# Rescheduling of the layer-norm statistics, shift and apply steps over the attention units, with the ScalarE apply split in two

A Trainium2 kernel in raw Bass, reviewed for correctness before it was run.

## The reference

~~~python
import numpy as np
import jax
import jax.numpy as jnp
def _softmax(x, axis=-1):
    return jax.nn.softmax(x, axis=axis)
def _gelu(x):
    return jax.nn.gelu(x, approximate=True)
def _silu(x):
    return jax.nn.silu(x)
def _sigmoid(x):
    return jax.nn.sigmoid(x)
def _layernorm(x, axis=-1, eps=1e-05):
    m = jnp.mean(x, axis=axis, keepdims=True)
    v = jnp.var(x, axis=axis, keepdims=True)
    return (x - m) / jnp.sqrt(v + eps)
def _scatter_add(tgt, idx, src, axis=0):
    return tgt.at[idx].add(src)
def _segment_sum(src, seg, n):
    return jax.ops.segment_sum(src, seg, n)
kernel_name = 'mk_seq_preln_d1_jaxref_r8_ccb9d7'
def setup_inputs(seed: int=0):
    np.random.seed(seed)
    _w = jnp.asarray
    def _L0_attn_setup():
        import jax, jax.numpy as jnp
        import numpy as np
        B, S, D = (2, 512, 256)
        H, HKV, DH = (16, 4, 128)
        CHUNK = 64
        GROUPS = H // HKV
        def _alibi_slopes(n_heads):
            i = jnp.arange(1, n_heads + 1, dtype=jnp.float32)
            return jnp.exp2(-8.0 * i / n_heads)
        def _rope(x):
            s, d = (x.shape[2], x.shape[3])
            inv_freq = 1.0 / 10000.0 ** (jnp.arange(0, d, 2, dtype=jnp.float32) / d)
            freqs = jnp.arange(s, dtype=jnp.float32)[:, None] * inv_freq[None, :]
            cos = jnp.concatenate([jnp.cos(freqs), jnp.cos(freqs)], axis=-1)
            sin = jnp.concatenate([jnp.sin(freqs), jnp.sin(freqs)], axis=-1)
            x1, x2 = (x[..., :d // 2], x[..., d // 2:])
            rot = jnp.concatenate([-x2, x1], axis=-1)
            return x * cos[None, None] + rot * sin[None, None]
        def _lightning_attn(q, k, v):
            b, h, s, dh = q.shape
            nc = s // CHUNK
            lam = _alibi_slopes(h)
            r = jnp.arange(CHUNK, dtype=jnp.float32)
            diff = r[:, None] - r[None, :]
            diag = jnp.where(diff >= 0, jnp.exp(-lam[:, None, None] * diff), 0.0)
            q_dec = jnp.exp(-lam[:, None] * (r + 1.0))
            k_dec = jnp.exp(-lam[:, None] * (CHUNK - 1.0 - r))
            blk = jnp.exp(-lam * CHUNK)
            qc = q.reshape(b, h, nc, CHUNK, dh).transpose(2, 0, 1, 3, 4)
            kc = k.reshape(b, h, nc, CHUNK, dh).transpose(2, 0, 1, 3, 4)
            vc = v.reshape(b, h, nc, CHUNK, dh).transpose(2, 0, 1, 3, 4)
            def step(kv, inp):
                qi, ki, vi = inp
                scores = jnp.einsum('bhid,bhjd->bhij', qi, ki) * diag[None]
                o_intra = jnp.einsum('bhij,bhje->bhie', scores, vi)
                o_inter = jnp.einsum('bhid,bhde->bhie', qi * q_dec[None, :, :, None], kv)
                kv = blk[None, :, None, None] * kv + jnp.einsum('bhjd,bhje->bhde', ki * k_dec[None, :, :, None], vi)
                return (kv, o_intra + o_inter)
            kv0 = jnp.zeros((b, h, dh, dh), q.dtype)
            _, o = jax.lax.scan(step, kv0, (qc, kc, vc))
            return o.transpose(1, 2, 0, 3, 4).reshape(b, h, s, dh)
        key = jax.random.key(seed)
        ks = jax.random.split(key, 5)
        sc = 0.02
        return {'x': jax.random.normal(ks[0], (B, S, D), jnp.float32), 'wq': jax.random.normal(ks[1], (H * DH, D), jnp.float32) * sc, 'wk': jax.random.normal(ks[2], (HKV * DH, D), jnp.float32) * sc, 'wv': jax.random.normal(ks[3], (HKV * DH, D), jnp.float32) * sc, 'wo': jax.random.normal(ks[4], (D, H * DH), jnp.float32) * sc}
    _L0_attn_in = _L0_attn_setup()
    def _L0_ffn_setup():
        import jax, jax.numpy as jnp
        import numpy as np
        B, S, D, H = (4, 256, 256, 1024)
        def fwht(x):
            orig_shape = x.shape
            n = orig_shape[-1]
            x = x.reshape(-1, n)
            h = 1
            while h < n:
                xb = x.reshape(-1, n // (2 * h), 2, h)
                a = xb[:, :, 0, :]
                b = xb[:, :, 1, :]
                x = jnp.stack([a + b, a - b], axis=2).reshape(-1, n)
                h *= 2
            scale = jnp.asarray(1.0 / np.sqrt(n), dtype=x.dtype)
            return (x * scale).reshape(orig_shape)
        key = jax.random.key(seed)
        kx, k1, k2, k3 = jax.random.split(key, 4)
        x = jax.random.normal(kx, (B, S, D), dtype=jnp.float32)
        W1 = jax.random.normal(k1, (H, D), dtype=jnp.float32) * (1.0 / np.sqrt(D))
        W2 = jax.random.normal(k2, (D, H), dtype=jnp.float32) * (1.0 / np.sqrt(H))
        W3 = jax.random.normal(k3, (H, D), dtype=jnp.float32) * (1.0 / np.sqrt(D))
        return {'x': x, 'W1': W1, 'W2': W2, 'W3': W3}
    _L0_ffn_in = _L0_ffn_setup()
    _d = {'L0_attn_x': _L0_attn_in['x'], 'L0_attn_wq': _L0_attn_in['wq'], 'L0_attn_wk': _L0_attn_in['wk'], 'L0_attn_wv': _L0_attn_in['wv'], 'L0_attn_wo': _L0_attn_in['wo'], 'L0_ffn_W1': _L0_ffn_in['W1'], 'L0_ffn_W2': _L0_ffn_in['W2'], 'L0_ffn_W3': _L0_ffn_in['W3']}
    _x0 = _d['L0_attn_x']
    _d['L0_attn_x'] = jax.random.normal(jax.random.fold_in(jax.random.key(seed), 1), (4, 256, 256), dtype=_x0.dtype)
    del _x0
    return _d
def reference(L0_attn_x, L0_attn_wq, L0_attn_wk, L0_attn_wv, L0_attn_wo, L0_ffn_W1, L0_ffn_W2, L0_ffn_W3):
    def _L0_attn_ref(x, wq, wk, wv, wo):
        import jax, jax.numpy as jnp
        import numpy as np
        B, S, D = (2, 512, 256)
        H, HKV, DH = (16, 4, 128)
        CHUNK = 64
        GROUPS = H // HKV
        def _alibi_slopes(n_heads):
            i = jnp.arange(1, n_heads + 1, dtype=jnp.float32)
            return jnp.exp2(-8.0 * i / n_heads)
        def _rope(x):
            s, d = (x.shape[2], x.shape[3])
            inv_freq = 1.0 / 10000.0 ** (jnp.arange(0, d, 2, dtype=jnp.float32) / d)
            freqs = jnp.arange(s, dtype=jnp.float32)[:, None] * inv_freq[None, :]
            cos = jnp.concatenate([jnp.cos(freqs), jnp.cos(freqs)], axis=-1)
            sin = jnp.concatenate([jnp.sin(freqs), jnp.sin(freqs)], axis=-1)
            x1, x2 = (x[..., :d // 2], x[..., d // 2:])
            rot = jnp.concatenate([-x2, x1], axis=-1)
            return x * cos[None, None] + rot * sin[None, None]
        def _lightning_attn(q, k, v):
            b, h, s, dh = q.shape
            nc = s // CHUNK
            lam = _alibi_slopes(h)
            r = jnp.arange(CHUNK, dtype=jnp.float32)
            diff = r[:, None] - r[None, :]
            diag = jnp.where(diff >= 0, jnp.exp(-lam[:, None, None] * diff), 0.0)
            q_dec = jnp.exp(-lam[:, None] * (r + 1.0))
            k_dec = jnp.exp(-lam[:, None] * (CHUNK - 1.0 - r))
            blk = jnp.exp(-lam * CHUNK)
            qc = q.reshape(b, h, nc, CHUNK, dh).transpose(2, 0, 1, 3, 4)
            kc = k.reshape(b, h, nc, CHUNK, dh).transpose(2, 0, 1, 3, 4)
            vc = v.reshape(b, h, nc, CHUNK, dh).transpose(2, 0, 1, 3, 4)
            def step(kv, inp):
                qi, ki, vi = inp
                scores = jnp.einsum('bhid,bhjd->bhij', qi, ki) * diag[None]
                o_intra = jnp.einsum('bhij,bhje->bhie', scores, vi)
                o_inter = jnp.einsum('bhid,bhde->bhie', qi * q_dec[None, :, :, None], kv)
                kv = blk[None, :, None, None] * kv + jnp.einsum('bhjd,bhje->bhde', ki * k_dec[None, :, :, None], vi)
                return (kv, o_intra + o_inter)
            kv0 = jnp.zeros((b, h, dh, dh), q.dtype)
            _, o = jax.lax.scan(step, kv0, (qc, kc, vc))
            return o.transpose(1, 2, 0, 3, 4).reshape(b, h, s, dh)
        b, s, _ = x.shape
        q = jnp.einsum('bsd,ed->bse', x, wq).reshape(b, s, H, DH).transpose(0, 2, 1, 3)
        k = jnp.einsum('bsd,ed->bse', x, wk).reshape(b, s, HKV, DH).transpose(0, 2, 1, 3)
        v = jnp.einsum('bsd,ed->bse', x, wv).reshape(b, s, HKV, DH).transpose(0, 2, 1, 3)
        q = _rope(q)
        k = _rope(k)
        k = jnp.repeat(k, GROUPS, axis=1)
        v = jnp.repeat(v, GROUPS, axis=1)
        o = _lightning_attn(q, k, v)
        o = o.transpose(0, 2, 1, 3).reshape(b, s, H * DH)
        return jnp.einsum('bse,de->bsd', o, wo)
    def _L0_ffn_ref(x, W1, W2, W3):
        import jax, jax.numpy as jnp
        import numpy as np
        B, S, D, H = (4, 256, 256, 1024)
        def fwht(x):
            orig_shape = x.shape
            n = orig_shape[-1]
            x = x.reshape(-1, n)
            h = 1
            while h < n:
                xb = x.reshape(-1, n // (2 * h), 2, h)
                a = xb[:, :, 0, :]
                b = xb[:, :, 1, :]
                x = jnp.stack([a + b, a - b], axis=2).reshape(-1, n)
                h *= 2
            scale = jnp.asarray(1.0 / np.sqrt(n), dtype=x.dtype)
            return (x * scale).reshape(orig_shape)
        up_gate = jnp.einsum('bsd,hd->bsh', x, W1)
        up_lin = jnp.einsum('bsd,hd->bsh', x, W3)
        hidden = jax.nn.silu(up_gate) * up_lin
        hidden = fwht(hidden)
        out = jnp.einsum('bsh,dh->bsd', hidden, W2)
        return out
    x = L0_attn_x
    x = x + _L0_attn_ref(_layernorm(x, axis=-1), L0_attn_wq, L0_attn_wk, L0_attn_wv, L0_attn_wo)
    x = x + _L0_ffn_ref(_layernorm(x, axis=-1), L0_ffn_W1, L0_ffn_W2, L0_ffn_W3)
    return x
_drawn_inputs = setup_inputs
def setup_inputs(seed=0):
    import zlib
    import numpy as np
    out = dict(_drawn_inputs(seed))
    spreads = {}
    factors = {}
    for name, (base, spread) in spreads.items():
        noise = np.random.default_rng([zlib.crc32(name.encode()), seed]).standard_normal(out[name].shape)
        drawn = base * np.exp(spread * noise) if base else spread * noise
        out[name] = jnp.asarray(drawn.astype(out[name].dtype))
    for name, factor in factors.items():
        out[name] = (out[name] * factor).astype(out[name].dtype)
    return out
~~~

## The kernel before

This version passed the check below.

Parts that the change does not touch are left out, as marked.

~~~python
from contextlib import ExitStack
import numpy as np
import concourse.bass as bass
from concourse import mybir
F32 = mybir.dt.float32
F32R = mybir.dt.float32r
ALU = mybir.AluOpType
ACT = mybir.ActivationFunctionType
P = 128
D = 256
KD = D // P
SEQ = 256
NSEQ = 4
HALVES = 2
TOK = NSEQ * SEQ // HALVES
BH = TOK // SEQ
TT = TOK // P
HEADS = 16
KVH = 4
PAIRS = HEADS // 2
PPG = PAIRS // KVH
HID = 1024
HT = HID // P
EPS = 1e-5
UNITS = HALVES * PAIRS
CH = 1024
AT_K, AT_V, AT_Q, AT_O = 0, CH, 2 * CH, 6 * CH
W_COLS = 10 * CH
AT_W2 = AT_K
AT_FF = AT_Q
CHUNKS = [("wv", 0, AT_V), ("wq", 0, AT_Q), ("wk", 0, AT_K), ("wq", 1, AT_Q + CH), ("wo", 0, AT_O),
          ("wq", 2, AT_Q + 2 * CH), ("wo", 1, AT_O + CH), ("wq", 3, AT_Q + 3 * CH), ("wo", 2, AT_O + 2 * CH),
          ("wo", 3, AT_O + 3 * CH),
          ("w1", 0, AT_FF), ("w3", 0, AT_FF + CH), ("w1", 1, AT_FF + 2 * CH), ("w3", 1, AT_FF + 3 * CH),
          ("w2", 0, AT_W2), ("w2", 1, AT_W2 + CH)]
CHUNK_NO = {(w, i): n for n, (w, i, _) in enumerate(CHUNKS)}
SLOTS = 3
FIRST_CHUNKS = 5
FIRST = ((2, 0, D), (1, 0, D), (1, D, 2 * D))
FIRST_OF = {n: at for n, _, at in FIRST}
WARM_FIRST, WARM_NEXT = 13, 1
LOW_ON_DVE = (0, 3, 5, 7)
START = [("X", 0, k) for k in range(KD)] + [("K", 0, 0), ("Q", 0, 0), ("Q", 0, 1), ("V", 0, 0), ("V", 0, 1), ("V", 0, 2), ("V", 0, 3), ("Q", 0, 2), ("Q", 0, 3)]
def queries(u):
    c, p = divmod(u + 2, PAIRS)
    return [("Q", c, 2 * p), ("Q", c, 2 * p + 1)] if u + 2 < UNITS else []
def key(u):
    c, p = divmod(u + 2, PAIRS)
    return [("K", c, p // PPG)] if u + 2 < UNITS and p % PPG == 0 else []
def values(u):
    return [("V", 1, t) for t in range(TT)] if u == PAIRS else []
def turned(u):
    c, p = divmod(u, PAIRS)
    return [("X", c + 1, k) for k in range(KD)] if p == PAIRS - 3 else []
def unit_chunk(u):
    if u < PAIRS:
        return FIRST_CHUNKS + u if FIRST_CHUNKS + u < CHUNK_NO[("w1", 0)] else None
    return {9: CHUNK_NO[("w1", 0)], 11: CHUNK_NO[("w3", 0)],
            12: CHUNK_NO[("w1", 1)], 13: CHUNK_NO[("w3", 1)]}.get(u)
LIN = START + [i for u in range(UNITS) for i in values(u)[:2] + queries(u) + values(u)[2:] + key(u) + turned(u)]
LIN_NO = {item: n for n, item in enumerate(LIN)}
ROPE = [i for i in LIN if i[0] in "KQ"]
ROPE_NO = {item: n for n, item in enumerate(ROPE)}
V_NO = {item: n for n, item in enumerate(i for i in LIN if i[0] == "V")}
X_NO = {item: n for n, item in enumerate(i for i in LIN if i[0] == "X")}
SUM_ON_DVE = (0, 1, 2, 3)
ROPE_LOW_ON_DVE = (0, 1, 2, 3)
S_FIRST0, S_SECOND, S_FIRST1 = range(3)
S_OF_SEQ = (S_FIRST0, S_FIRST1)
W2_TILES = 4
def build(nc, x, wk, wv, wq, wo, w1, w3, w2, cos, sin, decay, ident, hadamard, out):
    dram = {"wk": wk, "wv": wv, "wq": wq, "wo": wo, "w1": w1, "w3": w3, "w2": w2}
    with ExitStack() as ctx:
        def sb(name, shape, dt=F32):
            return ctx.enter_context(nc.sbuf_tensor(name, shape, dt))
        def sem(name):
            return ctx.enter_context(nc.semaphore(name))
        w_hi = sb("w_hi", [P, W_COLS], F32R)
        w_lo = sb("w_lo", [P, W_COLS], F32R)
        w_raw = sb("w_raw", [P, SLOTS, CH])
        x_sb = sb("x_sb", [P, HALVES * TT, D])
        xn = sb("xn", [P, TT, D])
        xt_hi = sb("xt_hi", [P, KD, TOK], F32R)
        xt_lo = sb("xt_lo", [P, KD, TOK], F32R)
        k_hi = sb("k_hi", [P, 2, TOK], F32R)
        k_lo = sb("k_lo", [P, 2, TOK], F32R)
        v_hid = sb("v_hid", [P, 2, TT * KVH * P], F32R)
        q_hid = sb("q_hid", [P, 2, 2 * 2 * TOK], F32R)
        rope_a = sb("rope_a", [P, 2, TOK])
        rope_b = sb("rope_b", [P, 2, TOK])
        qk = sb("qk", [P, 2, TOK])
        p_hi = sb("p_hi", [P, 3, TOK], F32R)
        p_lo = sb("p_lo", [P, 3, TOK], F32R)
        o_hi = sb("o_hi", [P, BH, 2, SEQ], F32R)
        o_lo = sb("o_lo", [P, BH, 2, SEQ], F32R)
        cos_sb = sb("cos_sb", [P, SEQ])
        sin_sb = sb("sin_sb", [P, SEQ])
        decay_sb = sb("decay_sb", [P, HEADS, SEQ])
        ident_sb = sb("ident_sb", [P, P])
        had_raw = sb("had_raw", [P, P])
        had = sb("had", [P, P], F32R)
        stats = sb("stats", [P, TT, 6])
        mean_var = sb("mean_var", [P, TT, 2])
        var_eps = sb("var_eps", [P, TT])
        rstd = sb("rstd", [P, TT])
        shift = sb("shift", [P, TT])
        minus_half = sb("minus_half", [P, TT])
        bank = [ctx.enter_context(nc.psum_tensor(f"bank{i}", [P, 512], F32)) for i in range(8)]
        s_bank = bank[2:5]
        o_bank = bank[5]
        y_bank = bank[6:8]
        up_bank = (bank[0:2], bank[2:4])
        t_bank = bank[4:6]
        down_bank = (bank[6], bank[7], bank[4], bank[5])
        v_hi = v_hid[:, 0, :].rearrange("p (t g e) -> p t g e", t=TT, g=KVH)
        v_lo = v_hid[:, 1, :].rearrange("p (t g e) -> p t g e", t=TT, g=KVH)
        q_hi = q_hid[:, 0, :].rearrange("p (s h t) -> p s h t", s=2, h=2)
        q_lo = q_hid[:, 1, :].rearrange("p (s h t) -> p s h t", s=2, h=2)
        hid_hi = v_hid[:, :, :].rearrange("p a (h t) -> p (a h) t", t=TOK)
        hid_lo = q_hid[:, :, :].rearrange("p a (h t) -> p (a h) t", t=TOK)
        xn_flat = xn[:, :, :].rearrange("p t d -> p (t d)")
        x_loaded = [sem(f"x_loaded{i}") for i in range(NSEQ)]
        ident_loaded, tables_loaded = sem("ident_loaded"), sem("tables_loaded")
        first_loaded = [sem(f"first_loaded{i}") for i in range(len(FIRST))]
        first_hi, first_lo = sem("first_hi"), sem("first_lo")
        decay_loaded = [sem(f"decay_loaded{i}") for i in range(4)]
        had_loaded = sem("had_loaded")
        w_loaded = [sem(f"w_loaded{s}") for s in range(SLOTS)]
        stored, zeroed = sem("stored"), sem("zeroed")
        w_hi_done, had_done = sem("w_hi_done"), sem("had_done")
        w_lo_dve, w_lo_pool = sem("w_lo_dve"), sem("w_lo_pool")
        stats_done, mv_done, eps_done = sem("stats_done"), sem("mv_done"), sem("eps_done")
        half_set, rstd_done = sem("half_set"), sem("rstd_done")
        xn_dve, xn_act = sem("xn_dve"), sem("xn_act")
        shift_done = sem("shift_done")
# ... lines 136 to 169 left out
        def lin_bank(n):
            return bank[n] if n < len(bank) else bank[n % 2]
        def rope_dst(item):
            kind, _, n = item
            if kind == "K":
                return k_hi[:, n % 2, :], k_lo[:, n % 2, :]
            return q_hi[:, n // 2 % 2, n % 2, :], q_lo[:, n // 2 % 2, n % 2, :]
        def w2_part(w, m):
            return w[:, AT_W2 + m * 512:AT_W2 + (m + 1) * 512]
        def w2_tile(w, h):
            return w[:, AT_W2:AT_W2 + 2 * CH].rearrange("p (c a d) -> p c a d", c=2, a=HT)[:, :, h, :]
        @block.sync
        def _(sp):
# ... lines 183 to 186 left out
            def load_chunk(n):
                if n >= SLOTS:
                    wait_low_weights(sp, n - SLOTS)
                w, i, _ = CHUNKS[n]
                a = FIRST_OF.get(n, 0)
                sp.dma_start(w_raw[:, n % SLOTS, a:], dram[w][i][:, a:]).then_inc(w_loaded[n % SLOTS], 16)
            def load_x(i):
# ... lines 194 to 223 left out
        def _(pe):
            def product(o, a_hi, a_lo, b_hi, b_lo, first, last, shared=False):
                pe.matmul(o, a_hi, b_hi, start=first, stop=False, skip_group_check=shared)
                pe.matmul(o, a_hi, b_lo, start=False, stop=False, skip_group_check=shared)
                return pe.matmul(o, a_lo, b_hi, start=False, stop=last, skip_group_check=shared)
            def lin_wait(item):
                n = LIN_NO[item]
                if n >= len(bank):
                    pe.wait_ge(lin_free, (n - 2 if n >= len(bank) + 2 else n - len(bank)) + 1)
                return lin_bank(n)
            def transpose_norm(dst, full, i, k):
                for t in range(TT):
# ... lines 236 to 298 left out
            def scores(u, s):
                c, p = divmod(u, PAIRS)
                ks, qs = p // PPG % 2, p % 2
                needed = max(ROPE_NO[("Q", c, 2 * p + 1)], ROPE_NO[("K", c, p // PPG)])
# ... lines 303 to 319 left out
            def attend(u, b):
                c, p = divmod(u, PAIRS)
                g = p // PPG
                pe.wait_ge(p_lo_done, 3 * u + (S_FIRST1 if b else S_SECOND) + 1)
# ... lines 324 to 333 left out
            def project_out(u, b):
                c, p = divmod(u, PAIRS)
                pe.wait_ge(o_lo_done, 2 * u + b + 1)
                wait_low_weights(pe, CHUNK_NO[("wo", p // 2)])
                if c and p == 0:
                    pe.wait_ge(x2_done, BH * (c - 1) + b + 1)
                for h in range(2):
                    w = slice(AT_O + (2 * p + h) * D, AT_O + (2 * p + h + 1) * D)
                    for t in range(2):
                        a = slice(t * P, (t + 1) * P)
                        last = product(y_bank[b][:, t * D:(t + 1) * D], o_hi[:, b, h, a], o_lo[:, b, h, a],
                                       w_hi[:, w], w_lo[:, w], p == 0 and h == 0 and t == 0,
                                       p == PAIRS - 1 and h == 1 and t == 1, shared=True)
                if p == PAIRS - 1:
                    last.then_inc(y_full, 1)
            def up(c, h):
# ... lines 350 to 366 left out
            def transform(m):
# ... lines 368 to 376 left out
                pe.matmul(t_bank[m % 2][:], had[:], w2_part(w_lo, m), start=False, stop=True).then_inc(t_full, 1)
            def down(c, h, tiles):
                pe.wait_ge(hid_lo_done, c * HT + h + 1)
                for t in tiles:
                    if h == 0 and c:
                        pe.wait_ge(out_done, t + 1)
# ... lines 383 to 442 left out
            for k in range(KD):
                pe.wait_ge(t_free, W2_TILES - KD + k + 1)
                transpose_norm(t_bank[k], t_full, 3, k)
            for tiles in ((0, 1), (2, 3)):
                for h in range(HT):
                    down(0, h, tiles)
            for h in range(HT + 3):
                if h < HT:
# ... lines 451 to 454 left out
        def _(act):
# ... lines 456 to 460 left out
            def high_weights(n):
                _, _, at = CHUNKS[n]
                a = FIRST_OF.get(n, 0)
                act.wait_ge(w_loaded[n % SLOTS], 16 * (n // SLOTS + 1))
                if n >= CHUNK_NO[("w1", 0)]:
# ... lines 466 to 472 left out
            def high_x_first(b):
                n = LIN_NO[("X", 0, b)]
                act.wait_ge(lin_full, n + 1)
                act.activation(xt_hi[:, :, b * SEQ:(b + 1) * SEQ], lin_bank(n)[:].rearrange("p (k t) -> p k t", k=KD),
                               ACT.Copy).then_inc(x_hi_done, 1)
            def norm_apply(i, tiles):
                half = i % HALVES
                act.wait_ge(shift_done, i + 1)
                if i:
                    act.wait_ge(lin_full, LIN_NO[("X", i - 1, KD - 1)] + 1)
                for t in tiles:
                    act.activation(xn[:, t, :], x_sb[:, half * TT + t, :], ACT.Identity, bias=shift[:, t:t + 1],
                                   scale=rstd[:, t:t + 1]).then_inc(xn_act, 1)
# ... lines 486 to 499 left out
                r = ROPE_NO[item]
                wait_rope_sum(act, r)
                act.activation(rope_dst(item)[0], qk[:, r % 2, :], ACT.Copy).then_inc(rope_hi, 1)
            def high_p(u, s):
                n = 3 * u + s
                act.wait_ge(mask_done, n + 1)
                if u:
                    act.wait_ge(o_full, 2 * u - (s == S_FIRST0))
                act.activation(p_hi[:, s, :], s_bank[s][:], ACT.Copy).then_inc(p_hi_done, 1)
            def high_o(u, b):
                act.wait_ge(o_full, 2 * u + b + 1)
                act.activation(o_hi[:, b, :, :].rearrange("p h t -> p (h t)"), o_bank[:],
                               ACT.Copy).then_inc(o_hi_done, 1)
            def silu(n):
                act.wait_ge(up_full, n + 1)
                if n >= 2:
                    act.wait_ge(hid_done, n - 1)
                act.activation(rope_a[:, n % 2, :], up_bank[n % 2][0][:], ACT.Silu).then_inc(silu_done, 1)
            def high_hid(n):
                act.wait_ge(hid_done, n + 1)
                if n < 4:
                    act.wait_ge(o_full, 2 * UNITS - 1 + n // 2)
                act.activation(hid_hi[:, n % HT, :], rope_b[:, n % 2, :], ACT.Copy).then_inc(hid_hi_done, 1)
            def high_w2(dc):
                _, _, at = CHUNKS[CHUNK_NO[("w2", dc)]]
                act.wait_ge(fly_done, 3 * (dc + 1))
                act.activation(w_hi[:, at:at + CH], xn_flat, ACT.Copy).then_inc(w2_hi_done, 1)
            def high_t(m):
                act.wait_ge(t_full, m + 1)
                dst = w2_part(w_hi, m) if m < W2_TILES else xt_hi[:, m - W2_TILES, :]
                act.activation(dst, t_bank[m % 2][:], ACT.Copy).then_inc(t_hi_done, 1)
            def fill(*lists):
                for items in lists:
                    for item in items:
                        if item[0] == "X":
                            high_x(*item[1:])
                        elif item[0] == "V":
                            high_v(*item[1:])
                        else:
                            swap(item)
            act.dma_start(ident_sb[:], ident).then_inc(ident_loaded, 16)
            act.dma_start(x_sb[:, 2:4, :], x[1]).then_inc(x_loaded[1], 16)
            high_first(0)
            high_first(1)
            high_x_first(0)
            norm_apply(0, (3,))
            high_first(2)
            high_x_first(1)
            high_weights(0)
            high_weights(1)
            swap(("K", 0, 0))
            swap(("Q", 0, 0))
            high_rope(("K", 0, 0))
            swap(("Q", 0, 1))
            high_rope(("Q", 0, 0))
            high_v(0, 0)
            high_rope(("Q", 0, 1))
            high_weights(2)
            high_v(0, 1)
            high_v(0, 2)
            high_v(0, 3)
            swap(("Q", 0, 2))
            high_weights(3)
            high_p(0, S_FIRST0)
            high_p(0, S_SECOND)
            swap(("Q", 0, 3))
            high_rope(("Q", 0, 2))
            high_rope(("Q", 0, 3))
            high_weights(4)
            for u in range(UNITS):
                if u:
                    before = queries(u - 1)
                    fill(key(u - 1) + turned(u - 1))
                    for item in before[:1]:
                        high_rope(item)
                    high_p(u, S_FIRST0)
                    for item in before[1:]:
                        high_rope(item)
                    high_o(u - 1, 1)
                    high_p(u, S_SECOND)
                fill(values(u)[:2] + queries(u)[:1])
                for item in key(u - 1) if u else []:
                    high_rope(item)
                fill(queries(u)[1:])
                high_p(u, S_FIRST1)
                if u in (UNITS - 2, UNITS - 1):
                    silu(u - UNITS + 2)
                fill(values(u)[2:3])
                high_o(u, 0)
                fill(values(u)[3:])
                if unit_chunk(u) is not None:
                    high_weights(unit_chunk(u))
                if u % PAIRS == 4:
                    norm_apply(u // PAIRS + 1, range(TT))
            high_hid(0)
            high_hid(1)
            high_w2(0)
            silu(2)
            high_o(UNITS - 1, 1)
            high_hid(2)
            act.wait_ge(had_loaded, 16)
            act.activation(had[:], had_raw[:], ACT.Copy).then_inc(had_done, 1)
            silu(3)
            high_hid(3)
            high_w2(1)
            for n in range(4, HALVES * HT):
                silu(n)
                if n == 6:
                    high_t(2)
                    high_t(3)
                high_hid(n)
                if n == 4:
                    high_t(0)
                    high_t(1)
                if n == 7:
                    high_t(4)
                    high_t(5)
            for n in (5, 7):
                act.wait_ge(out_done, n + 1)
                act.dma_start(out[n], x_sb[:, n, :]).then_inc(stored, 16)
        @block.gpsimd
        def _(pool):
            def inverse_deviation(n, t):
                pool.wait_ge(eps_done, n + 1)
                pool.tensor_tensor(rstd[:, t], var_eps[:, t], minus_half[:, t], ALU.pow).then_inc(rstd_done, 1)
            def rope_add(item):
                r = ROPE_NO[item]
                pool.wait_ge(rope_parts, r + 1)
                if r >= 2:
                    wait_rope_low(pool, r - 2)
                pool.tensor_tensor(qk[:, r % 2, :], rope_a[:, r % 2, :], rope_b[:, r % 2, :],
                                   ALU.add).then_inc(rope_sum_pool, 1)
            def low_rope(item):
                r = ROPE_NO[item]
                hi, lo = rope_dst(item)
                pool.wait_ge(rope_hi, r + 1)
                pool.tensor_tensor(lo, qk[:, r % 2, :], hi.bitcast(F32), ALU.subtract).then_inc(rope_lo_pool, 1)
            def low_weights(n):
                _, _, at = CHUNKS[n]
                a = FIRST_OF.get(n, 0)
                pool.wait_ge(w_hi_done, n + 1)
                pool.tensor_tensor(w_lo[:, at + a:at + CH], w_raw[:, n % SLOTS, a:],
                                   w_hi[:, at + a:at + CH].bitcast(F32), ALU.subtract).then_inc(w_lo_pool, 1)
            def butterfly(dc, step):
                n = CHUNK_NO[("w2", dc)]
                if step:
                    pool.wait_ge(fly_done, 3 * dc + step)
                else:
                    pool.wait_ge(w_loaded[n % SLOTS], 16 * (n // SLOTS + 1))
                    if dc:
                        pool.wait_ge(w2_lo_done, dc)
                    else:
                        pool.wait_ge(lin_full, LIN_NO[("X", 2, KD - 1)] + 1)
                src, dst = w_raw[:, n % SLOTS, :], xn_flat
                if step == 1:
                    src, dst = dst, src
                s, d = (a.rearrange("p (m two r) -> p m two r", m=1 << step, two=2) for a in (src, dst))
                pool.tensor_tensor(d[:, :, 0, :], s[:, :, 0, :], s[:, :, 1, :], ALU.add)
                pool.tensor_tensor(d[:, :, 1, :], s[:, :, 0, :], s[:, :, 1, :], ALU.subtract).then_inc(fly_done, 1)
            pool.memset(minus_half[:], -0.5).then_inc(half_set, 1)
            pool.memset(o_hi[:, 0, :, :].bitcast(F32), 0.0).then_inc(zeroed, 1)
            pool.wait_ge(half_set, 1)
            inverse_deviation(0, slice(0, 2))
            inverse_deviation(1, slice(2, TT))
            low_weights(1)
            low_weights(2)
            rope_add(("Q", 0, 3))
            low_rope(("Q", 0, 3))
            low_weights(4)
            for u in range(UNITS):
                if u:
                    before = queries(u - 1)
                    for item in before[:1]:
                        low_rope(item)
                    if u % PAIRS == 3:
                        inverse_deviation(u // PAIRS + 2, slice(0, TT))
                    for item in key(u - 1):
                        rope_add(item)
                    for item in before[1:] + key(u - 1):
                        low_rope(item)
                for item in queries(u):
                    rope_add(item)
                if unit_chunk(u) is not None and unit_chunk(u) not in LOW_ON_DVE:
                    low_weights(unit_chunk(u))
                if u >= UNITS - 2:
                    for step in range(3):
                        butterfly(u - UNITS + 2, step)
            inverse_deviation(4, slice(0, TT))
        @block.vector
        def _(dve):
            def tile_stats(i, t):
                half = i % HALVES
                if i >= HALVES:
                    dve.wait_ge(x2_done, BH * half + t // 2 + 1)
                else:
                    dve.wait_ge(x_loaded[BH * half + t // 2], 16)
                if i:
                    dve.wait_ge(mv_done, TT * i)
                dve.bn_stats(stats[:, t, :], x_sb[:, half * TT + t, :]).then_inc(stats_done, 1)
            def tile_mean(i, t):
                dve.wait_ge(stats_done, TT * i + t + 1)
                dve.bn_aggr(mean_var[:, t, :], stats[:, t, :]).then_inc(mv_done, 1)
            def add_eps(i, t):
                dve.wait_ge(mv_done, TT * i + t.stop)
                dve.tensor_scalar(var_eps[:, t], mean_var[:, t, 1], EPS, None, ALU.add).then_inc(eps_done, 1)
            def norm_variance(i):
                for t in range(TT):
                    tile_mean(i, t)
                add_eps(i, slice(0, TT))
            def norm_shift(i, t):
                dve.wait_ge(rstd_done, i + 2)
                if i:
                    dve.wait_ge(xn_act, 1 + TT * (i - 1))
                dve.scalar_tensor_tensor(shift[:, t], mean_var[:, t, 0], -1.0, rstd[:, t], ALU.mult,
                                         ALU.mult).then_inc(shift_done, 1)
            def norm_apply(i, tiles):
                half = i % HALVES
                dve.wait_ge(rstd_done, i + 2 if i or tiles[0] >= 2 else 1)
                if i:
                    dve.wait_ge(lin_full, LIN_NO[("X", i - 1, KD - 1)] + 1)
                if i == 3:
                    dve.wait_ge(w2_lo_done, 2)
                for t in tiles:
                    dve.tensor_scalar(xn[:, t, :], x_sb[:, half * TT + t, :], mean_var[:, t, 0:1], rstd[:, t:t + 1],
                                      ALU.subtract, ALU.mult).then_inc(xn_dve, 1)
            def low_first(i):
                n, a, b = FIRST[i]
                at = CHUNKS[n][2]
                dve.wait_ge(first_hi, i + 1)
                dve.tensor_tensor(w_lo[:, at + a:at + b], w_raw[:, n % SLOTS, a:b],
                                  w_hi[:, at + a:at + b].bitcast(F32), ALU.subtract).then_inc(first_lo, 1)
            def low_weights(n):
                _, _, at = CHUNKS[n]
                dve.wait_ge(w_hi_done, n + 1)
                dve.tensor_tensor(w_lo[:, at:at + CH], w_raw[:, n % SLOTS, :], w_hi[:, at:at + CH].bitcast(F32),
                                  ALU.subtract).then_inc(w_lo_dve, 1)
            def low_x(i, k):
                n = LIN_NO[("X", i, k)]
                dve.wait_ge(x_hi_done, X_NO[("X", i, k)] + 1)
                dve.tensor_tensor(xt_lo[:, k, :], lin_bank(n)[:], xt_hi[:, k, :].bitcast(F32),
                                  ALU.subtract).then_inc(lin_free, 1)
            def low_x_first(b):
                n = LIN_NO[("X", 0, b)]
                i = slice(b * SEQ, (b + 1) * SEQ)
                dve.wait_ge(x_hi_done, b + 1)
                dve.tensor_tensor(xt_lo[:, :, i], lin_bank(n)[:].rearrange("p (k t) -> p k t", k=KD),
                                  xt_hi[:, :, i].bitcast(F32), ALU.subtract).then_inc(lin_free, 1)
            def low_v(c, t):
                n = LIN_NO[("V", c, t)]
                dve.wait_ge(v_hi_done, V_NO[("V", c, t)] + 1)
                dve.tensor_tensor(v_lo[:, t, :, :].rearrange("p g e -> p (g e)"), lin_bank(n)[:],
                                  v_hi[:, t, :, :].rearrange("p g e -> p (g e)").bitcast(F32),
                                  ALU.subtract).then_inc(lin_free, 1)
            def rotate(item):
                n, r = LIN_NO[item], ROPE_NO[item]
# ... lines 755 to 774 left out
            def mask(u, s):
                c, p = divmod(u, PAIRS)
                n = 3 * u + s
                dve.wait_ge(s_full, n + 1)
# ... lines 779 to 796 left out
            def add_attention(c, b):
                dve.wait_ge(y_full, BH * c + b + 1)
                tiles = x_sb[:, c * TT + 2 * b:c * TT + 2 * b + 2, :]
                dve.tensor_tensor(tiles, y_bank[b][:].rearrange("p (t d) -> p t d", t=2), tiles,
                                  ALU.add).then_inc(x2_done, 1)
            def hidden(n):
# ... lines 803 to 815 left out
                                  ALU.subtract).then_inc(w2_lo_done, 1)
            def low_t(m):
                dve.wait_ge(t_hi_done, m + 1)
                if m < W2_TILES:
                    dst, hi = w2_part(w_lo, m), w2_part(w_hi, m)
                else:
                    dst, hi = xt_lo[:, m - W2_TILES, :], xt_hi[:, m - W2_TILES, :]
                dve.tensor_tensor(dst, t_bank[m % 2][:], hi.bitcast(F32), ALU.subtract).then_inc(t_free, 1)
            def finish(n):
                dve.wait_ge(down_full, n + 1)
                dve.tensor_tensor(x_sb[:, n, :], down_bank[n % TT][:, 0:D], x_sb[:, n, :],
                                  ALU.add).then_inc(out_done, 1)
            def fill(*lists):
                for items in lists:
                    for item in items:
                        if item[0] == "X":
                            low_x(*item[1:])
                        elif item[0] == "V":
                            low_v(*item[1:])
                        else:
                            rotate(item)
            for b in range(BH):
                for t in (2 * b, 2 * b + 1):
                    tile_stats(0, t)
                for t in (2 * b, 2 * b + 1):
                    tile_mean(0, t)
                add_eps(0, slice(2 * b, 2 * b + 2))
            low_first(0)
            norm_apply(0, (0,))
            norm_apply(0, (1,))
            low_first(1)
            norm_shift(0, slice(3, TT))
            norm_apply(0, (2,))
            low_x_first(0)
            low_first(2)
            low_x_first(1)
            low_weights(0)
            dve.wait_ge(tables_loaded, 32)
            rotate(("K", 0, 0))
            rope_add(("K", 0, 0))
            rotate(("Q", 0, 0))
            low_rope(("K", 0, 0))
            rope_add(("Q", 0, 0))
            rotate(("Q", 0, 1))
            low_rope(("Q", 0, 0))
            rope_add(("Q", 0, 1))
            low_rope(("Q", 0, 1))
            fill(START[5:9])
            mask(0, S_FIRST0)
            mask(0, S_SECOND)
            low_p(0, S_FIRST0)
            low_weights(3)
            rotate(("Q", 0, 2))
            rope_add(("Q", 0, 2))
            rotate(("Q", 0, 3))
            low_rope(("Q", 0, 2))
            low_p(0, S_SECOND)
            for u in range(UNITS):
                if u:
                    mask(u, S_FIRST0)
                    mask(u, S_SECOND)
                    fill(key(u - 1) + turned(u - 1))
                    low_p(u, S_FIRST0)
                    low_o(u - 1, 1)
                    low_p(u, S_SECOND)
                fill(values(u)[:1])
                mask(u, S_FIRST1)
                if u == PAIRS + 1:
                    add_attention(0, 1)
                fill(values(u)[1:2] + queries(u))
                if u in (UNITS - 2, UNITS - 1):
                    hidden(u - UNITS + 2)
                fill(values(u)[2:3])
                low_o(u, 0)
                low_p(u, S_FIRST1)
                if u == PAIRS:
                    add_attention(0, 0)
                fill(values(u)[3:])
                if unit_chunk(u) in LOW_ON_DVE:
                    low_weights(unit_chunk(u))
                i, p = u // PAIRS + 1, u % PAIRS
                for t in ((0,), (1, 2), (3,))[p] if p < 3 else ():
                    tile_stats(i, t)
                if p == 2:
                    norm_variance(i)
                if p == 3:
                    norm_shift(i, slice(0, TT))
            low_hid(0)
            low_hid(1)
            low_w2(0)
            hidden(2)
            low_o(UNITS - 1, 1)
            add_attention(1, 0)
            low_hid(2)
            hidden(3)
            low_hid(3)
            add_attention(1, 1)
            for t in range(TT):
                tile_stats(3, t)
            norm_variance(3)
            hidden(4)
            low_w2(1)
            low_hid(4)
            low_t(0)
            low_t(1)
            hidden(5)
            low_hid(5)
            norm_apply(3, range(TT))
            hidden(6)
            low_t(2)
            low_t(3)
            low_hid(6)
            hidden(7)
            low_hid(7)
            low_t(4)
            low_t(5)
            for n in range(TT):
                finish(n)
            for n in range(HT, 2 * HT):
                hidden(n)
                low_hid(n)
            for n in range(TT, 2 * TT):
                finish(n)
def tables():
    f = np.float32
    inv_freq = f(1.0) / f(10000.0) ** (np.arange(0, P, 2, dtype=f) / f(P))
    angle = (np.arange(SEQ, dtype=f)[None, :] * inv_freq[:, None]).astype(f).astype(np.float64)
    cos = np.concatenate([np.cos(angle)] * 2).astype(f)
    sin = np.concatenate([-np.sin(angle), np.sin(angle)]).astype(f)
    lam = np.exp2(f(-8.0) * np.arange(1, HEADS + 1, dtype=f) / f(HEADS)).astype(np.float64)
    lag = np.arange(SEQ)[None, :] - np.arange(P)[:, None]
    decay = np.where(lag[:, None, :] >= 0, np.exp(-lam[None, :, None] * np.maximum(lag, 0)[:, None, :]), 0.0)
    decay = decay.astype(f).reshape(P, 4, 4, SEQ).transpose(1, 0, 2, 3)
    signs = np.array([[-1.0 if bin(i & j).count("1") % 2 else 1.0 for j in range(P)] for i in range(P)])
    return {"cos": cos, "sin": sin, "decay": decay, "ident": np.eye(P, dtype=f),
            "hadamard": (signs / np.sqrt(HID)).astype(f)}
def layouts(x, wq, wk, wv, wo, w1, w2, w3):
    def stationary(w):
        r = w.reshape(-1, 4, P, KD, P).transpose(0, 4, 1, 3, 2)
        return r.reshape(-1, P, 4 * KD * P)
    return {
        "x": x.reshape(NSEQ, 2, P, D).transpose(0, 2, 1, 3),
        "wk": stationary(wk),
        "wv": wv.reshape(1, KVH * P, KD, P).transpose(0, 3, 2, 1).reshape(1, P, CH),
        "wq": stationary(wq),
        "wo": wo.reshape(D, 4, 4, P).transpose(1, 3, 2, 0).reshape(4, P, CH),
        "w1": stationary(w1),
        "w3": stationary(w3),
        "w2": w2.reshape(2, P, HT, P).transpose(0, 3, 2, 1).reshape(2, P, CH),
    }
def kernel(L0_attn_x, L0_attn_wq, L0_attn_wk, L0_attn_wv, L0_attn_wo, L0_ffn_W1, L0_ffn_W2, L0_ffn_W3):
    import concourse.bacc as bacc
    from concourse.bass_utils import run_bass_kernel_spmd
    laid = layouts(*(np.asarray(a) for a in (L0_attn_x, L0_attn_wq, L0_attn_wk, L0_attn_wv, L0_attn_wo,
                                              L0_ffn_W1, L0_ffn_W2, L0_ffn_W3)))
    laid.update(tables())
    nc = bacc.Bacc("TRN2", target_bir_lowering=False, num_devices=1)
    arrays, args = {}, {}
    for name, a in laid.items():
        a = np.ascontiguousarray(a)
        arrays[f"in_{name}"] = a
        args[name] = nc.dram_tensor(f"in_{name}", a.shape, mybir.dt.from_np(a.dtype), kind="ExternalInput").ap()
    out = nc.dram_tensor("out", (HALVES * TT, P, D), F32, kind="ExternalOutput").ap()
    build(nc, out=out, **args)
    r = run_bass_kernel_spmd(nc, [arrays], core_ids=[0])
    return r.results[0]["out"].reshape(NSEQ, SEQ, D)
~~~

## The change

The change replaces the modular placement of the second and third layer norms by explicit tables, `STATS_AT`, `SHIFT_AT` and `APPLY_AT`, indexed by unit. For the second half's attention norm, the statistics move from units 0 to 2 to units 3 and 4, and the shift and apply move to unit 5, close to the transposes that use them. ScalarE's four `norm_apply` tiles are issued as two pairs, one in the middle of a unit and one at its end, so that no single run of four activations delays the attention work.

~~~diff
--- before.py
+++ after.py
@@ -51,8 +51,13 @@
     return [("V", 1, t) for t in range(TT)] if u == PAIRS else []
 def turned(u):
     c, p = divmod(u, PAIRS)
     return [("X", c + 1, k) for k in range(KD)] if p == PAIRS - 3 else []
+STATS_AT = {3: (0,), 4: (1, 2, 3), 8: (0,), 9: (1, 2), 10: (3,)}
+SHIFT_AT, APPLY_AT = (5, 11), (5, 12)
+def norm_part(u):
+    tiles = STATS_AT.get(u, ())
+    return u // PAIRS + 1, tiles, TT - 1 in tiles
 def unit_chunk(u):
     if u < PAIRS:
         return FIRST_CHUNKS + u if FIRST_CHUNKS + u < CHUNK_NO[("w1", 0)] else None
     return {9: CHUNK_NO[("w1", 0)], 11: CHUNK_NO[("w3", 0)],
@@ -576,8 +581,10 @@
                     for item in before[1:]:
                         high_rope(item)
                     high_o(u - 1, 1)
                     high_p(u, S_SECOND)
+                if u in APPLY_AT:
+                    norm_apply(u // PAIRS + 1, range(2))
                 fill(values(u)[:2] + queries(u)[:1])
                 for item in key(u - 1) if u else []:
                     high_rope(item)
                 fill(queries(u)[1:])
@@ -588,10 +595,10 @@
                 high_o(u, 0)
                 fill(values(u)[3:])
                 if unit_chunk(u) is not None:
                     high_weights(unit_chunk(u))
-                if u % PAIRS == 4:
-                    norm_apply(u // PAIRS + 1, range(TT))
+                if u in APPLY_AT:
+                    norm_apply(u // PAIRS + 1, range(2, TT))
             high_hid(0)
             high_hid(1)
             high_w2(0)
             silu(2)
@@ -670,9 +677,9 @@
                 if u:
                     before = queries(u - 1)
                     for item in before[:1]:
                         low_rope(item)
-                    if u % PAIRS == 3:
+                    if u in SHIFT_AT:
                         inverse_deviation(u // PAIRS + 2, slice(0, TT))
                     for item in key(u - 1):
                         rope_add(item)
                     for item in before[1:] + key(u - 1):
@@ -892,14 +899,14 @@
                     add_attention(0, 0)
                 fill(values(u)[3:])
                 if unit_chunk(u) in LOW_ON_DVE:
                     low_weights(unit_chunk(u))
-                i, p = u // PAIRS + 1, u % PAIRS
-                for t in ((0,), (1, 2), (3,))[p] if p < 3 else ():
+                i, tiles, whole = norm_part(u)
+                for t in tiles:
                     tile_stats(i, t)
-                if p == 2:
+                if whole:
                     norm_variance(i)
-                if p == 3:
+                if u in SHIFT_AT:
                     norm_shift(i, slice(0, TT))
             low_hid(0)
             low_hid(1)
             low_w2(0)
~~~

## The check

The check is the build for the chip, then a run in the instruction-level simulator with its race detector on. The run must end, and the outputs must be finite and agree with the reference within bounds. The ways it can end:

A. it passes
B. a data race: two accesses to the same memory (SBUF, PSUM or DRAM) that nothing orders, a PSUM bank conflict among them
C. a semaphore race: a wait that different increments can meet, or an increment or clear that is not ordered with a wait and can change what the wait sees
D. deadlock or hang: instructions wait on each other for ever, whether the build finds the cycle, the simulator stops, or the run times out
E. NaN or inf turns up in an output or on the way
F. wrong values: finite, but they differ from the reference by more than the check allows
G. a read of memory that was never written or still holds another tile's data, or an access out of bounds
H. the build refuses the kernel: no space, an operand or instruction that the hardware rules do not allow, or a check of the builder such as low-precision accumulation
I. the chip stops the program with an error

## The review, before the run

All synchronisation here is by hand, so moving a step means comparing its place in each engine's program order with what it waits for.

**Norm 1, unit 5 (least trust).** ScalarE now runs `norm_apply(1, range(2))` right after `high_p(5, S_SECOND)`. It is ahead of `fill(values(u)[:2] + queries(u)[:1])`, `high_p(u, S_FIRST1)` and `high_o(u, 0)`. Its first instruction is `act.wait_ge(shift_done, i + 1)`, which needs 2.

- Only VectorE's `norm_shift` increments `shift_done`. `norm_shift(0, slice(3, TT))` in the prologue gives 1. The next call is `if u in SHIFT_AT: norm_shift(i, slice(0, TT))`, with 5 in `SHIFT_AT`.
- That call stands at the bottom of VectorE's unit 5, after `fill(values(u)[1:2] + queries(u))`, `low_o(5, 0)` and `low_p(5, S_FIRST1)`.
- `low_p(5, S_FIRST1)` subtracts the rounded high part from the scores, so it needs `high_p(5, S_FIRST1)`, the 18th increment of `p_hi_done`. ScalarE has issued 17 when it stops at `shift_done`.
- `low_o(5, 0)` likewise needs `high_o(5, 0)`, and `rotate(("Q", 0, 14))` should need its ScalarE `swap`. All of these lie behind the blocked wait.

The bodies of `rotate`, `low_p` and `low_o` are left out. The subtractions must nevertheless wait for their high parts, or the earlier version would have raced. ScalarE therefore waits for the end of VectorE's unit 5, while VectorE cannot pass the middle of unit 5 without ScalarE. GpSimd does not break the cycle: `inverse_deviation(2, ...)` raises `rstd_done` to 3, but VectorE never reaches the shift that consumes it. PE cannot raise `shift_done`.

The old placement had the shift at the end of unit 3 and the apply at the end of unit 4, a full unit apart. The second new half-apply, at the end of ScalarE's unit 5, would be legal alone; the early half is not.

**Norm 2, units 8 to 12.** The shift is at the end of VectorE's unit 11 and the first apply in the middle of ScalarE's unit 12. VectorE's unit 11 needs only ScalarE work from unit 11 or earlier, so this half is safe.

**Statistics.** `tile_stats(1, t)` at units 3 and 4 waits for `x_loaded[2]` or `x_loaded[3]`, and for `mv_done` of 4, which the prologue supplies. `norm_variance(1)` runs at the end of unit 4, because `TT - 1 in tiles` holds only there and at unit 10. `add_eps(1, ...)` waits for 8 and has it. `eps_done` then reaches 3, which GpSimd's `inverse_deviation(2, ...)` waits for at unit 5. For norm 2, `x2_done` reaches 1 at unit 8 and 2 at unit 9, before the tiles that need it.

**Counts.** Each of the two moved norms still gives four `xn_act` increments on ScalarE, one `shift_done` and one `rstd_done`. `range(2)` and `range(2, TT)` cover all tiles once and in order. `norm_part` gives i = 1 for units 3 and 4 and i = 2 for units 8 to 10. The same i holds at units 5 and 11 for the shift.

**Reuse.** `xn` is overwritten only after `lin_full` shows that the previous transposes are done. `rstd` and `shift` are rewritten later than before, behind the same waits, so no new race appears ahead of unit 5.

**Build, shapes, numerics.** No tile, bank, dtype or operand shape changes, and no value is computed differently. Nothing new is read uninitialised.

Chances: A 3%, B 1%, C 1%, D 93%, E 0.5%, F 0.5%, G 0.5%, H 0.5%, I 0%.

Forecast: D

## The result

The version deadlocked.

~~~text
DeadlockException: Deadlock detected!
simulate(): machine quiescent with 6 timeline(s) still parked — deadlock:
  core 0 I-2394: parked on SemWait { wait: SyncWait { sync_type: semaphore, id: 132, ant_name: Some("shift_done"), wait_mode: sem_ge_imm, wait_value: Some(2), wait_reg: None }, receive_overhead_ns: 4 }
  core 0 I-2904: parked on SemWait { wait: SyncWait { sync_type: semaphore, id: 143, ant_name: Some("rope_hi"), wait_mode: sem_ge_imm, wait_value: Some(18), wait_reg: None }, receive_overhead_ns: 35 }
  core 0 I-2906: parked on DeviceAcquire { device: Engine { engine: Pool, component: WAIT_STAGE }, role: OTHER, parts: DeviceParts { mask: 65535, mode: 0 } }
  core 0 I-3314: parked on SemWait { wait: SyncWait { sync_type: semaphore, id: 137, ant_name: Some("swapped"), wait_mode: sem_ge_imm, wait_value: Some(19), wait_reg: None }, receive_overhead_ns: 11 }
  core 0 I-730: parked on SemWait { wait: SyncWait { sync_type: semaphore, id: 134, ant_name: Some("lin_free"), wait_mode: sem_ge_imm, wait_value: Some(25), wait_reg: None }, receive_overhead_ns: 12 }
  core 0 I-90: parked on SemWait { wait: SyncWait { sync_type: semaphore, id: 124, ant_name: Some("w_lo_pool"), wait_mode: sem_ge_imm, wait_value: Some(7), wait_reg: None }, receive_overhead_ns: 0 }
  Core 0: DVE waits for ACT, ACT waits for DVE.
  Core 0: DVE is stuck at I-3314 (EventSemaphore, just before kernel.py:768): swapped (Sem137) is 18 and must be >= 19. ACT I-2400 (Activation, kernel.py:503) would add 1, but comes 5 instructions after I-2394, where ACT is stuck; 21 more instructions would add to it.
  Core 0: ACT is stuck at I-2394 (EventSemaphore, just before kernel.py:489): shift_done (Sem132) is 1 and must be >= 2. DVE I-3327 (TensorScalarPtr, kernel.py:720) would add 1, but comes 9 instructions after I-3314, where DVE is stuck; 1 more instruction would add to it.
  Core 0: PL is stuck at I-2904 (TensorTensor, kernel.py:643): rope_hi (Sem143) is 17 and must be >= 18. ACT I-2402 (Activation, kernel.py:507) would add 1, but comes 6 instructions after I-2394, where ACT is stuck; 22 more instructions would add to it.
  Core 0: PE is stuck at I-730 (EventSemaphore, just before kernel.py:245): lin_free (Sem134) is 24 and must be >= 25. DVE I-3315 (TensorTensor, kernel.py:768) would add 1, but comes 1 instruction after I-3314, where DVE is stuck; 29 more instructions would add to it.
[cut]
~~~

## The repair

A later version passed the same check. Against the failing version:

~~~diff
--- before.py
+++ after.py
@@ -872,18 +872,20 @@
             mask(0, S_SECOND)
             low_p(0, S_FIRST0)
             low_weights(3)
             rotate(("Q", 0, 2))
             rope_add(("Q", 0, 2))
             rotate(("Q", 0, 3))
             low_rope(("Q", 0, 2))
             low_p(0, S_SECOND)
             for u in range(UNITS):
+                if u in SHIFT_AT:
+                    norm_shift(u // PAIRS + 1, slice(0, TT))
                 if u:
                     mask(u, S_FIRST0)
                     mask(u, S_SECOND)
                     fill(key(u - 1) + turned(u - 1))
                     low_p(u, S_FIRST0)
                     low_o(u - 1, 1)
                     low_p(u, S_SECOND)
                 fill(values(u)[:1])
                 mask(u, S_FIRST1)
@@ -899,20 +901,18 @@
                     add_attention(0, 0)
                 fill(values(u)[3:])
                 if unit_chunk(u) in LOW_ON_DVE:
                     low_weights(unit_chunk(u))
                 i, tiles, whole = norm_part(u)
                 for t in tiles:
                     tile_stats(i, t)
                 if whole:
                     norm_variance(i)
-                if u in SHIFT_AT:
-                    norm_shift(i, slice(0, TT))
             low_hid(0)
             low_hid(1)
             low_w2(0)
             hidden(2)
             low_o(UNITS - 1, 1)
             add_attention(1, 0)
             low_hid(2)
             hidden(3)
             low_hid(3)
~~~

## Which parts matter

Each of these was run through the same check:

- only the part of the repair at lines 881 to 881 (from `if u:`) of the failing version: failed with a data race ("RaceCondition: Single-core race (core 0) / WRITE(shift) without proper synchronization with prior op READ(shift) which is Activation instruction #113, but this WRITE is only synchronized with Activation instructions through #111. / Prior Instruction I-2415 : ACT Activation out=[dt.float32@xn_set+768:[[1024, 128], [1, 256]]] in=[dt.float32@x_sb_set+1792:[[2048, 128], [1, 256]], dt.float32@shift_set+3:[[4, 128], [1, 1]], dt.float32@rstd_set+3:[[4, 128], [1, 1]], 0] func=ActivationFunctionType.Identity  update:S[xn_act]++1")
- only the part of the repair at lines 908 to 909 (from `if u in SHIFT_AT:`) of the failing version: deadlocked, as before

## Why

ScalarE asks for the new shift in the middle of unit 5. VectorE computes it at the end of unit 5, behind work that needs ScalarE.

**ScalarE, unit 5, in code order.** Of the three steps that matter, `high_p(u, S_SECOND)` comes first, then the new `norm_apply(u // PAIRS + 1, range(2))`, then `fill(values(u)[:2] + queries(u)[:1])`. That fill issues the swap for the first query item. The apply begins with `act.wait_ge(shift_done, i + 1)`, and i is 1, so it needs 2. `norm_shift(0, slice(3, TT))` in VectorE's prologue gave the only increment so far.

**VectorE, unit 5, in code order.** `fill(values(u)[1:2] + queries(u))` comes in the middle, and `norm_shift(i, slice(0, TT))` stands at the bottom of the trip.

**Counting the items.** `START` holds five rope items. Units 0 to 4 add 3, 2, 3, 2 and 3, which makes 18. The first query of unit 5, `("Q", 0, 14)`, therefore has `ROPE_NO` 18 and its swap is the 19th. The tool shows VectorE at "swapped (Sem137) is 18 and must be >= 19" and ScalarE at "shift_done (Sem132) is 1 and must be >= 2". It places each missing increment behind the other engine's stop. So VectorE's `rotate` waits for ScalarE's swap, and ScalarE's apply waits for VectorE's shift.

**The other stops follow from these two.**
- GpSimd needs `rope_hi` 18. That is `low_rope` of `("K", 0, 3)`, number 17. ScalarE's `high_rope` for it comes after the blocked apply.
- PE needs `lin_free` 25. By `lin_wait` that is `LIN_NO` 26, the transpose `("X", 1, 0)`. It waits for the release of item 24, which is `("Q", 0, 14)` again.
- SP needs `w_lo_pool` 7, an increment that GpSimd makes.

**The repair** moves the shift to the top of VectorE's unit and deletes the call at the bottom. In unit 5 the shift then needs `rstd_done` 3. GpSimd supplies it early in its own unit 5, after `low_rope` of `("Q", 0, 12)`. ScalarE's `high_rope` for that item comes before the apply. The shift no longer stands behind the rotation, so the cycle is gone. This is a real cure: the order of the work changes and no wait is weakened.

**The runs of parts show that both lines of the move are needed.**
- With the new call added and the old one kept, the run fails with a data race on `shift`. The reader in the message takes `x_sb` offset 1792, tile 7, which is tile 3 of norm 1. The writer is not named. It fits the repeated `norm_shift(1, ...)` at the bottom of unit 5, whose own waits, `rstd_done` >= 3 and `xn_act` >= 1, do not cover unit 5's applies.
- With the old call removed and none added, the loop has no shift at all. `shift_done` stays at 1 and the run deadlocks as before.

`STATS_AT`, the `whole` test and the placement for unit 11 are not on the cycle; the shift of unit 11 is read in unit 12. The repair moves unit 11's shift too. Whether moving only unit 5's would pass was not run, and neither was putting all four applies back at the end of ScalarE's unit 5.

The bodies of `rotate` and `swap` are left out above. The semaphore names and counts in the message stand in for them.

## On a chip

A chip would hang as well: ScalarE and VectorE each run their own program in order, and neither of the two awaited increments can ever be issued. This rests on the code order and the tool's counts. The Trainium skill, page "Debugging Trainium Hangs", lists an unsatisfiable set of semaphore waits as a cause of a kernel-level hang, which there ends in an execute timeout.

## The review in hindsight

The review was right in both the cause and the letter. The deciding step was to put two places in program order side by side: "It is ahead of `fill(values(u)[:2] + queries(u)[:1])`" for ScalarE's apply, and "That call stands at the bottom of VectorE's unit 5" for the shift. It also checked that only VectorE raises `shift_done` and that the count stood at 1.

It was not wrong on this point, but it did not name VectorE's first stop. It led with `low_p(5, S_FIRST1)` and the 18th `p_hi_done` as one thing VectorE lacks, and named the rotation of `("Q", 0, 14)` last, with "should need". In VectorE's code `fill(values(u)[1:2] + queries(u))` comes before `low_o` and `low_p`, so the rotation is where VectorE stops first. The tool shows exactly that stop. The cycle and the forecast are the same either way.

The claim that the second half-apply "would be legal alone" was not run.

## What to carry to other kernels

When a consumer is moved earlier in one engine's program, find its producer in the other engine's program. List everything the producer's engine must finish first, and check that none of it needs, directly or through another engine, work that stands behind the consumer's wait. A shared trip number is not enough: here the shift and the apply were both in unit 5, one at the bottom and one in the middle. Move a producer whole: in the runs above, adding the new call without removing the old one raced on `shift`, and removing the old one alone still deadlocked.
